# A change to a kernel

A Trainium2 kernel in raw Bass. Each change is traced through the code before it is run; then its result is given, and at the end why.

## The inputs

From the reference program:

~~~python
kernel_name = 'mk_conv_preact_d4_conv_nhwc128_r2_e324a9'
~~~

The reference program's inputs, by name, type and shape:

~~~text
x: float32 [1, 256, 256, 64]
L0_conv_mask: float32 [1, 256, 256]
L0_conv_norm_w: float32 [64]
L0_conv_norm_b: float32 [64]
L0_conv_w_left: float32 [64, 64]
L0_conv_w_right: float32 [64, 64]
L0_conv_w_lgate: float32 [64, 64]
L0_conv_w_rgate: float32 [64, 64]
L0_conv_w_ogate: float32 [64, 64]
L0_conv_onorm_w: float32 [64]
L0_conv_onorm_b: float32 [64]
L0_conv_w_out: float32 [64, 64]
L1_conv_norm_a: float32 [64]
L1_conv_norm_b: float32 [64]
L1_conv_Wl: float32 [64, 64]
L1_conv_bl: float32 [64]
L1_conv_Wr: float32 [64, 64]
L1_conv_br: float32 [64]
L1_conv_Wlg: float32 [64, 64]
L1_conv_blg: float32 [64]
L1_conv_Wrg: float32 [64, 64]
L1_conv_brg: float32 [64]
L1_conv_Wog: float32 [64, 64]
L1_conv_bog: float32 [64]
L1_conv_on_a: float32 [64]
L1_conv_on_b: float32 [64]
L1_conv_Wo: float32 [64, 64]
L1_conv_bo: float32 [64]
L2_conv_mask: float32 [1, 256, 256]
L2_conv_w_a_p: float32 [64, 64]
L2_conv_b_a_p: float32 [64]
L2_conv_w_a_g: float32 [64, 64]
L2_conv_b_a_g: float32 [64]
L2_conv_w_b_p: float32 [64, 64]
L2_conv_b_b_p: float32 [64]
L2_conv_w_b_g: float32 [64, 64]
L2_conv_b_b_g: float32 [64]
L2_conv_w_g: float32 [64, 64]
L2_conv_b_g: float32 [64]
L2_conv_w_z: float32 [64, 64]
L2_conv_b_z: float32 [64]
L2_conv_ln_in_scale: float32 [64]
L2_conv_ln_in_bias: float32 [64]
L2_conv_ln_out_scale: float32 [64]
L2_conv_ln_out_bias: float32 [64]
L3_conv_ln_in_g: float32 [64]
L3_conv_ln_in_b: float32 [64]
L3_conv_ln_out_g: float32 [64]
L3_conv_ln_out_b: float32 [64]
L3_conv_Wl: float32 [64, 64]
L3_conv_bl: float32 [64]
L3_conv_Wr: float32 [64, 64]
L3_conv_br: float32 [64]
L3_conv_Wo: float32 [64, 64]
L3_conv_bo: float32 [64]
L3_conv_Wlg: float32 [64, 64]
L3_conv_blg: float32 [64]
L3_conv_Wrg: float32 [64, 64]
L3_conv_brg: float32 [64]
L3_conv_Wog: float32 [64, 64]
L3_conv_bog: float32 [64]
~~~

## The kernel

This version passes the check below. Parts that the changes do not touch are left out, as marked.

~~~python
from contextlib import ExitStack
import concourse.bass as bass
from concourse import mybir
F32 = mybir.dt.float32
BF16 = mybir.dt.bfloat16
F16 = mybir.dt.float16
ALU = mybir.AluOpType
ACT = mybir.ActivationFunctionType
P = 128
N = 256
C = 64
HALF = 32
NT = N // P
BLK = 16
COLS = 2048
NCH = N * N // 2 // COLS
BANK = 512
EPS = 1e-5
GW = 2 * BANK
X_SCALE = 1024.0
TOKENS = N * N // 2
W_SCALE = 1024.0
CREDIT = 64
LAYERS = [
    dict(k_is_b=True, masked=True, low=True, left_a=True, gate_first=True, div=1.0),
    dict(k_is_b=False, masked=False, low=False, left_a=False, gate_first=True, div=float(N)),
# ... lines 27 to 34 stand in the diff
    def __init__(self, handle):
        self.s, self.n = handle, CREDIT
def pipeline(eng, rounds, per, *stages):
    for k in range(per):
        for run, lag in stages:
            if k >= lag:
                run(0, k - lag)
    with eng.Fori(1, rounds) as i:
        for k in range(per):
            for run, lag in stages:
                run(i if k >= lag else i - 1, (k - lag) % per)
    for k in range(max(lag for _, lag in stages)):
        for run, lag in stages:
            if k < lag:
                run(rounds - 1, per + k - lag)
def build(nc, x_in, masks, consts, params, out):
    ctx = ExitStack()
    with ctx:
        def sb(name, shape, dt=F32):
            return ctx.enter_context(nc.sbuf_tensor(name, shape, dt))
        sems = []
        def sem(name):
            s = Sem(ctx.enter_context(nc.semaphore(name)))
            sems.append(s)
            return s
        XT = nc.dram_tensor("XT", [NT, 8, P, COLS], F32).ap()
        XH = nc.dram_tensor("XH", [NT, 4, C, 8, 8, 256], F16).ap()
        XHA = nc.dram_tensor("XHA", [4, C, NT, N // 2, P], F16).ap()
        OS = nc.dram_tensor("OS", [NT, N // 16, P, 2, 256], F32).ap()
        LR = sb("LR", [P, NT, C, N])
# ... lines 65 to 67 left out
        class Arena:
            def __init__(self, at=0):
                self.at = at
            def take(self, cols):
                v = flat[:, self.at:self.at + cols]
                self.at += cols
                assert self.at <= NT * C * N
                return v
        kept0 = sb("kept0", [P, HALF * N])
# ... lines 77 to 79 left out
        squares = [sb(f"squares{i}", [P, 4 * N]) for i in range(2)]
        rings = [[sb(f"{name}s", [P, 2 * BANK])[:, :], square[:, :]] for name, square in zip(("sig", "msg"), squares)]
        sig, msg = ([v[:, i * 256:(i + 1) * 256].rearrange("p (c m) -> p c m", c=C) for v in ring for i in range(4)]
                    for ring in rings)
        sum1 = sb("sum1", [P, NT, 2 * N])
        sum2 = sb("sum2", [P, NT, 2 * N])
        mask_sb = sb("mask_sb", [P, NT, N])
        kst = sb("kst", [P, K_END])
        prms = [sb(f"prm{i}", [P, W_END]) for i in range(2)]
        halves_of_w = [[sb(f"w{name}{i}", [P, 320], F16) for name in ("high", "low")] for i in range(2)]
        wogs = [[sb(f"wog{i}{part}", [P, P], F16) for part in range(2)] for i in range(2)]
        cen = sb("cen", [P, P])
        wout_cs = [sb(f"wout_c{i}", [P, P]) for i in range(2)]
        small = sb("small", [P, 16])
        stats = sb("stats", [P, 4 * NCH, 6])
        squares_out = sb("squares_out", [P, COLS], BF16)
        shift = small[:, 15:16]
        unscales = [small[:, i:i + 1] for i in (11, 13)]
        bias_cs = [small[:, i:i + 1] for i in (12, 14)]
        ones1 = sb("ones1", [1, P])
        ident_low = sb("ident_low", [P, P], BF16)
# ... lines 101 to 106 stand in the diff
        loaded = [sem(f"loaded{i}") for i in range(3)]
        landed = [sem(f"landed{i}") for i in range(4)]
        loaded_xh = [sem(f"loaded_xh{i}") for i in range(4)]
        loaded_xt = [sem(f"loaded_xt{i}") for i in range(4)]
        stored = [sem(f"stored{i}") for i in range(4)]
        prep = sem("prep")
        step = sem("step")
        enter_paired = sem("enter_paired")
        enter_turned = sem("enter_turned")
        enter_copied = sem("enter_copied")
# ... lines 117 to 128 stand in the diff
        gates_masked = sem("gates_masked")
        gate_masked_v = sem("gate_masked_v")
        products_ready = sem("products_ready")
        contracted = sem("contracted")
        copied = sem("copied")
        copied_v = sem("copied_v")
        channel_sums = sem("channel_sums")
        sums_taken = sem("sums_taken")
        squares_ready = sem("squares_ready")
# ... lines 138 to 159 left out
        K = lambda c, rows=P: kst[0:rows, c:c + P]
        def vector_of(number):
            return lambda i, rows=P: prms[number % 2][0:rows, W_VEC + i:W_VEC + i + 1]
# ... lines 163 to 178 left out
        def store_xh(sp, n, part, buf, k_is_b, stored_):
            ut, vb = n // 8, n % 8
            blocks = slice(0, 4, 3) if part == 0 else slice(1, 3)
            for w in range(2):
                rows = buf[C * w:C * w + C, :].rearrange("p (s f) -> p s f", s=2)
                if k_is_b:
                    to = XH[ut, blocks, :, vb, 4 * w:4 * w + 4, :].rearrange("s c g f -> c s (g f)")
                else:
                    to = XHA[blocks, :, ut, 16 * vb + 8 * w:16 * vb + 8 * w + 8, :].rearrange("s c j a -> c s (j a)")
                sp.dma_start(to, rows).then_inc(stored_.s, 16)
# ... lines 189 to 202 left out
        def fold(number):
# ... lines 204 to 207 left out
            most, scale = small[:, 8:9], small[:, 10:11]
# ... lines 209 to 219 left out
            def project_pe(pe):
                pe.wait_ge(folded.s, folded.n + (6 if late else 5))
                for cols, drop, blast_, last_ in ((slice(0, 256), K(K_DROP, C), blast, K(K_LAST, 1)),
# ... lines 223 to 225 left out
                    last = pe.matmul(projected_w[:, cols], last_, prm[0:1, W_BIAS:W_BIAS + 320][:, cols],
                                     start=False, stop=True)
                last.then_inc(weights.s, 1)
# ... lines 229 to 231 left out
            def turn_pe(pe):
                pe.wait_ge(weights.s, weights.n + 4)
                pe.transpose(most_row, most, K(K_IDENT)).then_inc(weights.s, 1)
# ... lines 235 to 240 left out
            def start(dve):
                dve.tensor_scalar(wfold, w_cat, vec(V_NW, C), None, ALU.mult).then_inc(folded.s, 1)
                dve.tensor_scalar(blast, K(K_LAST, C), vec(V_NB, C), None, ALU.mult).then_inc(folded.s, 1)
                dve.tensor_scalar(by_row(blast_gate), by_channel(K(K_LAST, C)), vec(V_NB, C), None, ALU.mult) \
                    .then_inc(folded.s, 1)
                dve.tensor_copy(by_row(drop_gate), by_channel(K(K_DROP, C))).then_inc(folded.s, 1)
                dve.tensor_copy(by_row(last_gate), by_channel(K(K_LAST, C))).then_inc(folded.s, 1)
                if late:
                    dve.tensor_scalar(wout_w, w_out, vec(V_OW), None, ALU.mult).then_inc(folded.s, 1)
# ... lines 250 to 255 left out
            def row(dve):
                if late:
                    dve.wait_ge(late_folded.s, late_folded.n + 1)
                    dve.tensor_copy(wout_c[:, :], centered_w).then_inc(late_folded.s, 1)
                    dve.tensor_tensor(bias_c, biased_w, vec(V_BO), ALU.add).then_inc(late_folded.s, 1)
                dve.wait_ge(weights.s, weights.n + 5)
                dve.reduce_max(small[0:1, 9:10], most_row, mybir.AxisListType.X).then_inc(weights.s, 1)
            def rest(dve):
# ... lines 264 to 267 left out
                dve.reciprocal(scale, most).then_inc(weights.s, 1)
                dve.wait_ge(weights.s, weights.n + 9)
                dve.tensor_scalar(most, scale, X_SCALE, None, ALU.mult).then_inc(weights.s, 1)
                dve.tensor_scalar(wproj, wproj, scale, None, ALU.mult).then_inc(weights.s, 1)
# ... lines 272 to 277 left out
                for part, w in enumerate((whigh, wlow)):
                    dve.tensor_tensor(wog[part][:, :].rearrange("p (s h) -> p h s", s=2),
                                      w[:, 256:320].unsqueeze(2).broadcast_to([P, C, 2]),
                                      kst[:, K_SIDE:K_SIDE + 2].unsqueeze(1).broadcast_to([P, C, 2]),
                                      ALU.mult).then_inc(weights.s, 1)
            return project_pe, turn_pe, spread_pe, on_act, start, copy, greatest, row, rest
# ... lines 284 to 287 left out
        ar = Arena(6 * COLS)
        e_n = xt_chunks[0:2] + [ar.take(COLS) for _ in range(2)]
        e_x = [ar.take(COLS) for _ in range(2)]
# ... lines 291 to 301 left out
        with nc.Block() as block:
# ... lines 303 to 306 left out
                for s in sems:
                    sp.sem_inc(s.s, CREDIT)
            @block.scalar
            def _(act):
                act.dma_start(kst[:, :], consts).then_inc(prep.s, 16)
                load_parameters(act, 0)
            @block.vector
            def _(dve):
# ... lines 315 to 320 stand in the diff
            def _(sp):
                for n in range(4, NCH):
                    sp.wait_ge(enter_paired.s, enter_paired.n + n - 3)
                    load_x(sp, n % 4, (n // 8, n % 8))
                for h in range(2):
                    sp.wait_ge(stored[h].s, stored[h].n + 64)
                for h in range(2):
                    sp.wait_ge(enter_paired.s, enter_paired.n + NCH - 3 + h)
                    load_xt_chunk(sp, h, h)
            @block.tensor
            def _(pe):
                def turn(t):
                    n, q = divmod(t, 4)
# ... lines 334 to 336 left out
                    for j in range(4):
                        last = pe.transpose(bank(t % 6).rearrange("p (g j r) -> p g j r", g=8, j=4)[:, :, j, :],
                                            e_x[n % 2][:, (4 * q + j) * P:(4 * q + j + 1) * P], K(K_IDENT))
                    last.then_inc(enter_turned.s, 1)
# ... lines 341 to 350 left out
            def _(act):
                def copy(t):
                    n, q = divmod(t, 4)
                    h = n % 2
                    if q == 0 and n < FROM_DRAM:
                        act.wait_ge(stored[h].s, stored[h].n + 16 * (n // 2))
# ... lines 357 to 360 left out
                    if q == 3 and n < FROM_DRAM:
                        act.wait_ge(enter_copied.s, enter_copied.n + t + 1)
                        act.dma_start(pair_chunk(XT, n // 8, n % 8), e_t[h]).then_inc(stored[h].s, 16)
# ... lines 364 to 399 left out
        def prepare(number, layer):
            mean, var = small[:, 0:1], small[:, 1:2]
            dev, second, logarithm, a, b, cb = (small[:, i:i + 1] for i in range(2, 8))
            from_sums, sum_of_x = number > 0, LAYERS[number - 1]["gate_first"]
            total, squared_total = small[:, 8:9], small[:, 9:10]
            with nc.Block() as block:
                @block.tensor
                def _(pe):
                    pe.wait_ge(step.s, step.n + 1)
                    pe.matmul(bank(0)[:, 0:1], K(K_GROUP), mean, start=True, stop=True).then_inc(step.s, 1)
                    pe.wait_ge(step.s, step.n + 4)
                    pe.matmul(bank(1)[:, 0:1], K(K_GROUP), second, start=True, stop=True).then_inc(step.s, 1)
                    pe.wait_ge(step.s, step.n + 8)
                    pe.matmul(bank(2)[:, 0:1], K(K_CENTER), b, start=True, stop=True).then_inc(step.s, 1)
                @block.scalar
                def _(act):
                    act.preload_act_table_set("natural_log_exp_and_others")
                    act.wait_ge(step.s, step.n + 5)
                    act.activation(logarithm, bank(1)[:, 0:1], ACT.Ln, bias=eps1[:, :]).then_inc(step.s, 1)
                    act.wait_ge(step.s, step.n + 6)
                    act.activation(a, logarithm, ACT.Exp, scale=-0.5).then_inc(step.s, 1)
                @block.vector
                def _(dve):
                    if from_sums:
# ... lines 424 to 428 left out
                        if sum_of_x:
                            dve.tensor_scalar(mean, total, 1.0 / TOKENS, None, ALU.mult).then_inc(step.s, 1)
                            dve.tensor_scalar(dev, total, 1.0 / TOKENS, shift, ALU.mult, ALU.add) \
                                .then_inc(summed_up.s, 1)
                        else:
                            dve.tensor_scalar(mean, total, 1.0 / TOKENS, shift, ALU.mult, ALU.subtract) \
                                .then_inc(step.s, 1)
                            dve.tensor_scalar(dev, total, 1.0 / TOKENS, None, ALU.mult).then_inc(summed_up.s, 1)
                        dve.wait_ge(summed_up.s, summed_up.n + 3)
                        dve.scalar_tensor_tensor(second, dev, -1.0, dev, ALU.mult, ALU.mult).then_inc(summed_up.s, 1)
                        dve.wait_ge(summed_up.s, summed_up.n + 4)
                        dve.scalar_tensor_tensor(var, squared_total, 1.0 / TOKENS, second, ALU.mult, ALU.add) \
# ... lines 441 to 447 left out
                    dve.scalar_tensor_tensor(second, dev, dev, var, ALU.mult, ALU.add).then_inc(step.s, 1)
                    dve.wait_ge(step.s, step.n + 7)
                    dve.tensor_scalar(b, bank(0)[:, 0:1], a, -1.0, ALU.mult, ALU.mult).then_inc(step.s, 1)
                    dve.tensor_scalar(cen[:, :], K(K_CENTER), a, None, ALU.mult).then_inc(step.s, 1)
                    dve.wait_ge(step.s, step.n + 10)
                    dve.tensor_copy(cb, bank(2)[:, 0:1]).then_inc(step.s, 1)
                    dve.tensor_scalar(shift, mean, -1.0, None, ALU.mult)
            advance((step, 11))
            if from_sums:
                advance((summed_up, 5))
        def norm(block, number, layer):
            ar = Arena(6 * COLS)
# ... lines 460 to 470 stand in the diff
                    sp.wait_ge(lows_ready.s, lows_ready.n + 2 * n + 2)
                    sp.sem_inc(tick.s, 1)
                    for part, v in enumerate((high[h], low[h])):
                        store_xh(sp, n, part, v, k_is_b, stored[h])
                for h in range(4):
                    sp.wait_ge(stored[h].s, stored[h].n)
                def store_entered(c):
                    sp.dma_start(pair_chunk(XT, c // 8, c % 8), entered(c)).then_inc(stored[2].s, 16)
                load_xt_chunk(sp, 2, 2)
                for n in range(NCH - 1):
                    if n + 3 < from_dram:
                        sp.wait_ge(centered.s, centered.n + 2 * n + 2)
# ... lines 483 to 487 left out
                for h in range(2):
                    sp.wait_ge(stored[h].s, stored[h].n + per * (4 if k_is_b else 5))
                load_xh_chunk(sp, 0, 0, k_is_b)
                store(NCH - 2, 0)
                load_xh_chunk(sp, 1, 1, k_is_b)
                store(NCH - 1, 1)
            @block.tensor
            def _(pe):
                def center(t):
                    n, u = divmod(t, 2)
# ... lines 498 to 508 stand in the diff
                            else:
                                cols = x[rows, :].rearrange("p (g j r) -> p j g r", g=8, j=16)[
# ... lines 511 to 565 stand in the diff
                for t in range(tiles + 1):
                    if t < tiles:
                        scale(t)
# ... lines 569 to 576 stand in the diff
            whigh, wlow = halves_of_w[number % 2]
            dest = LRb if layer["low"] else LR
            unscale = unscales[number % 2]
            by_vector, by_pool = (1, 5), (0, 2, 3, 4, 6, 7)
            each = 2 if masked else 1
            wide_gate = [v[:, u * BANK:(u + 1) * BANK].rearrange("p (c s m) -> p c s m", s=2, m=4)
                         for v in rings[0] for u in range(2)]
            def where(n, g):
                return g // 4, 16 * n + 4 * (g % 4)
            def both_sides(q):
                return banks[q][:, :].rearrange("p (s m c) -> p c s m", s=2, m=4)
            @block.sync
            def _(sp):
                if half == 1:
                    sp.wait_ge(stored[1].s, stored[1].n)
                    sp.wait_ge(summed.s, summed.n)
                for h in range(4 if half == 1 and layer["low"] else 2, 4):
                    load_xh_chunk(sp, h, h, k_is_b)
                if half == 0:
                    for h in range(3):
                        sp.wait_ge(stored[h].s, stored[h].n)
# ... lines 598 to 604 left out
            def _(pe):
                if half == 0:
                    pe.wait_ge(normed.s, normed.n)
                    pe.wait_ge(logged.s, logged.n)
# ... lines 609 to 618 left out
                with pe.Fori(0, NCH // 4) as i:
                    for h in range(4):
                        pe.wait_ge(landed[h].s, landed[h].n + 32 * i + 32)
                        if masked:
                            for g in range(8):
                                pe.wait_ge(products_ready.s, products_ready.n + 32 * i + 8 * h + g - 7)
                                for j in range(4):
                                    for part, w in enumerate((whigh, wlow)):
                                        last = pe.matmul(bank(g)[:, j * P:(j + 1) * P],
                                                         tokens(h, g // 4, g % 4, j, slice(0, P)),
                                                         w[:, half * P:(half + 1) * P], start=part == 0, stop=part == 1)
                                last.then_inc(projected.s, 1)
                            continue
                        for two in range(2):
# ... lines 633 to 638 left out
                            for q in (2 * two, 2 * two + 1):
                                for s, j in sides_last:
                                    rows = slice(C * s, C * s + C)
                                    last = pe.matmul(bank(2 * q + s)[:, j * P:(j + 1) * P], tokens(h, s, q, j, rows),
                                                     wlow[rows, half * P:(half + 1) * P], start=False, stop=j == 3)
                                    if (s, j) == (1, 3):
                                        last.then_inc(projected.s, 1)
            @block.scalar
            def _(act):
                if half == 0:
                    act.preload_act_table_set("sigmoid_and_others")
                if masked:
                    with act.Fori(0, NCH // 4) as i:
                        for h in range(4):
                            for g in range(8):
# ... lines 654 to 657 left out
                                if g in by_vector:
                                    act.wait_ge(gate_masked_v.s, gate_masked_v.n + 2 * (4 * i + h) + by_vector.index(g) - 1)
                                else:
                                    act.wait_ge(gates_masked.s, gates_masked.n + 6 * (4 * i + h) + by_pool.index(g) - 5)
                                act.activation(sig[g], bank(g).rearrange("p (m c) -> p c m", m=4)[:, C:, :],
                                               ACT.Sigmoid, scale=unscale).then_inc(gates_ready.s, 1)
                else:
                    with act.Fori(0, NCH // 4) as i:
                        for h in range(4):
                            for q in range(4):
# ... lines 668 to 672 left out
                                act.activation(wide_gate[q], both_sides(q)[:, C:, :, :],
                                               ACT.Sigmoid, scale=unscale).then_inc(gates_ready.s, 1)
            if masked:
                @block.gpsimd
                def _(pool):
                    with pool.Fori(0, NCH // 4) as i:
                        for h in range(4):
                            for g in by_pool:
# ... lines 681 to 686 left out
                                pool.tensor_tensor(msg[g], sig[g],
                                                   mask_sb[:, kt, bass.ds(m, 4)].unsqueeze(1).broadcast_to([P, C, 4]),
                                                   ALU.mult).then_inc(gates_masked.s, 1)
            @block.vector
            def _(dve):
                if half == 0:
                    dve.wait_ge(stored[0].s, stored[0].n)
                    dve.wait_ge(stored[2].s, stored[2].n)
                    dve.wait_ge(lows_ready.s, lows_ready.n)
                if masked:
                    with dve.Fori(0, NCH // 4) as i:
                        for h in range(4):
                            for g in range(8):
                                group = 32 * i + 8 * h + g
                                kt, m = where(4 * i + h, g)
                                if g + 1 in by_vector:
# ... lines 703 to 705 left out
                                    dve.tensor_tensor(msg[g + 1], sig[g + 1],
                                                      mask_sb[:, kt_v, bass.ds(m_v, 4)].unsqueeze(1).broadcast_to([P, C, 4]),
                                                      ALU.mult).then_inc(gate_masked_v.s, 1)
                                if g in by_vector:
                                    dve.wait_ge(gate_masked_v.s, gate_masked_v.n + 2 * (4 * i + h) + by_vector.index(g) + 1)
                                else:
                                    dve.wait_ge(gates_masked.s, gates_masked.n + 6 * (4 * i + h) + by_pool.index(g) + 1)
# ... lines 713 to 716 left out
                else:
                    with dve.Fori(0, NCH // 4) as i:
                        for h in range(4):
                            for q in range(4):
# ... lines 721 to 723 left out
                                dve.scalar_tensor_tensor(dest[:, q // 2, :, :].rearrange("p c (s r) -> p c s r", s=2)
                                                         [:, :, :, bass.ds(m, 4)],
                                                         both_sides(q)[:, 0:C, :, :], unscale, wide_gate[q],
                                                         ALU.mult, ALU.mult).then_inc(products_ready.s, 1)
# ... lines 728 to 736 left out
        class Homes:
            def __init__(self, number):
                layer = LAYERS[number]
                low, end, gate_first = layer["low"], number == len(LAYERS) - 1, layer["gate_first"]
# ... lines 741 to 778 left out
        def contract(block, number, layer):
# ... lines 780 to 789 left out
            def _(pe):
                pe.wait_ge(products_ready.s, products_ready.n)
                for e, (piece, g) in enumerate(parts):
# ... lines 793 to 801 left out
                    for c in range(4):
                        ch = 16 * cq + 4 * g + c
                        for kt in range(NT):
                            last = pe.matmul(banks[e % 3][:, c * N:(c + 1) * N],
                                             src[:, kt, off_a + ch, ut * P:(ut + 1) * P],
                                             src[:, kt, off_b + ch, :], start=kt == 0, stop=kt == NT - 1)
                    last.then_inc(contracted.s, 1)
            @block.scalar
            def _(act):
                for e, (piece, g) in enumerate(parts):
                    if more and e == 6:
                        fold_act(act)
                    if piece >= 2 and g == 0:
                        act.wait_ge(stored[piece % 2].s, stored[piece % 2].n + 16)
# ... lines 816 to 823 left out
                    act.activation(squares[e % 2][:, :].rearrange("p (c v r) -> p c v r", c=4, r=16),
                                   by_channel[piece % 2][:, 4 * g:4 * g + 4, :, :],
                                   ACT.Square).then_inc(squares_ready.s, 1)
# ... lines 827 to 883 left out
        def contract_low(block, number, layer, half):
# ... lines 885 to 896 left out
            def _(pe):
                def sum_channels(e):
# ... lines 899 to 903 left out
                    for two in range(2):
                        last = pe.matmul(by_channels(bank(4 + ut)), ident_low[:, :], result(e)[:, 2 * two:2 * two + 2, :],
# ... lines 906 to 908 left out
                for e, (ut, g) in enumerate(parts):
# ... lines 910 to 919 left out
                    for c in range(4):
                        for kt in range(NT):
                            last = pe.matmul(banks[e % 2][:, c * N:(c + 1) * N],
# ... lines 923 to 1026 left out
        def contract_kept(block, number, layer):
# ... lines 1028 to 1032 left out
            def _(pe):
                pe.wait_ge(products_ready.s, products_ready.n)
                for e, (ut, g) in enumerate(parts):
                    if e >= 3:
                        pe.wait_ge(copied.s, copied.n + e - 2)
                    for c in range(4):
                        for kt in range(NT):
                            last = pe.matmul(banks[e % 3][:, c * N:(c + 1) * N],
# ... lines 1041 to 1142 left out
        def root(act, ut, made=6):
            s2, log = sum2[:, ut, 0:N], sum2[:, ut, N:2 * N]
            n = moment.n + 8 * ut
            act.wait_ge(moment.s, n + made)
            act.activation(log, s2, ACT.Ln, bias=epso[:, :]).then_inc(moment.s, 1)
            act.wait_ge(moment.s, n + made + 1)
            act.activation(s2, log, ACT.Exp, scale=-0.5).then_inc(moment.s, 1)
# ... lines 1150 to 1155 left out
        def normalize_chunk(dve, layer, homes, c):
            ut, vb = at(c)
            by, op, done = (sum1, ALU.subtract, mean_off) if layer["gate_first"] else (sum2, ALU.mult, normalized)
            to = wide(homes.nrm[c % len(homes.nrm)])
            low = layer["low"]
# ... lines 1161 to 1166 left out
            dve.tensor_tensor(to[:, :, HALF:C, :], of_chunk(1), token(by, c, HALF), op).then_inc(done.s, 1)
        def finish(block, number, layer):
            low, gate_first, end, homes = layer["low"], layer["gate_first"], number == len(LAYERS) - 1, Homes(number)
# ... lines 1170 to 1182 left out
            tiles, SECOND, MOMENTS, AHEAD = 4 * NCH, 25, 9, 1 if gate_first else 0
# ... lines 1184 to 1188 left out
            def _(sp):
                def store(c):
                    ut, vb = at(c)
                    if end:
                        sp.wait_ge(tokens_ready.s, tokens_ready.n + 4 * c + 4)
                        sp.dma_start(out_nat[ut, :, :, vb * 1024:(vb + 1) * 1024],
                                     nat[c % 2].rearrange("p (s f) -> p s f", s=2)).then_inc(stored[c % 4].s, 16)
                    else:
                        sp.wait_ge(x_ready.s, x_ready.n + 4 * c + 4)
                        sp.dma_start(pair_chunk(XT, ut, vb), x_of(c)).then_inc(stored[c % 4].s, 16)
                for c in range(NCH + 2):
# ... lines 1200 to 1213 left out
                    if not end and c >= 2 and c + 2 < NCH:
                        sp.wait_ge(stored[(c - 2) % 4].s, stored[(c - 2) % 4].n + 16 * ((c - 2) // 4) + 16)
                        sp.wait_ge(stats_taken.s, stats_taken.n + c - 1)
                        load_xt(sp, homes, c + 2)
                if not end:
                    for h in range(2):
                        sp.wait_ge(stored[h].s, stored[h].n + 16)
                    sp.wait_ge(turned.s, turned.n + tiles - 4)
# ... lines 1222 to 1224 left out
                if end:
                    for h in range(4):
                        sp.wait_ge(stored[h].s, stored[h].n + 4 * NCH)
            @block.tensor
            def _(pe):
                def turn(t):
# ... lines 1231 to 1240 left out
                    for j in range(4):
                        last = pe.transpose(by_token(turn_bank(t))[:, :, j, :],
                                            n_t[c % len(nrm)][:, :, 4 * q + j], K(K_IDENT))
                    last.then_inc(turned.s, 1)
                def out_gate(t):
# ... lines 1246 to 1249 left out
                    for w, part in ((0, 0), (0, 1), (1, 0)):
                        x = xh[c % len(xh)][part]
                        last = pe.matmul(bank(2 + t % 2), wog[w][:, :], pair_cols(x, q) if k_is_b else by_b(x, q),
                                         start=(w, part) == (0, 0), stop=w == 1)
                    last.then_inc(gate_projected.s, 1)
# ... lines 1255 to 1259 left out
                def turn_back(t):
                    pe.wait_ge(x_ready.s, x_ready.n + t + 1)
                    pe.wait_ge(tokens_ready.s, tokens_ready.n + t - 1)
                    for j in range(4):
                        last = pe.transpose(bank(t % 2)[:, j * P:(j + 1) * P],
                                            homes.xo[:, (4 * (t % 4) + j) * P:(4 * (t % 4) + j + 1) * P], K(K_IDENT))
                    last.then_inc(turned_back.s, 1)
# ... lines 1267 to 1275 left out
            def _(act):
                def scale_shift(t):
                    act.wait_ge(turned.s, turned.n + t + 1)
                    if gate_first:
                        act.activation(turn_bank(t), turn_bank(t), ACT.Identity, bias=vec(V_OB),
                                       scale=vec(V_OW)).then_inc(scaled.s, 1)
# ... lines 1282 to 1284 left out
                def sigmoid(t):
                    act.wait_ge(gate_projected.s, gate_projected.n + t + 1)
                    act.wait_ge(gated_ready.s, gated_ready.n + t - 3)
                    act.activation(og[t % 4], bank(2 + t % 2), ACT.Sigmoid, scale=unscale).then_inc(gate_ready.s, 1)
                def back(t):
                    c, q = divmod(t, 4)
                    if q == 0 and c >= 2:
                        act.wait_ge(stored[(c - 2) % 4].s, stored[(c - 2) % 4].n + 16 * ((c - 2) // 4) + 16)
# ... lines 1293 to 1296 left out
                def square(t):
                    c, q = divmod(t, 4)
                    if c == NCH - 1:
                        act.wait_ge(x_ready.s, x_ready.n + t + 1)
                        act.wait_ge(stats_taken.s, stats_taken.n + c + q)
                        act.activation(pair_cols(squares_out[:, :], q), pair_cols(x_of(c), q), ACT.Square, bias=shift,
                                       accum_out=stats[:, c + q, 1:2]).then_inc(stats_taken.s, 1)
                    elif q == 3:
                        act.wait_ge(x_ready.s, x_ready.n + t + 1)
                        act.wait_ge(stats_taken.s, stats_taken.n + c)
                        act.activation(squares_out[:, :], x_of(c), ACT.Square, bias=shift,
                                       accum_out=stats[:, c, 1:2]).then_inc(stats_taken.s, 1)
# ... lines 1309 to 1320 left out
            def _(pool):
                def normalize(k):
# ... lines 1323 to 1326 left out
                    pool.tensor_tensor(v, v, token(sum2, c, C), ALU.mult).then_inc(normalized.s, 1)
                def add(t):
# ... lines 1329 to 1334 left out
                    pool.tensor_tensor(by_b(x_of(c), q) if end else by_token_cols(x_of(c), q),
                                       by_token(gated[t % 4]), by_token_cols(xi[c % len(xi)], q),
                                       ALU.add).then_inc(x_ready.s, 1)
# ... lines 1338 to 1345 left out
            def _(dve):
# ... lines 1347 to 1357 left out
                def gate(t):
# ... lines 1359 to 1361 left out
                    dve.tensor_tensor(gated[t % 4], turn_bank(t), og[t % 4], ALU.mult).then_inc(gated_ready.s, 1)
                def add(t):
# ... lines 1364 to 1380 left out
                else:
                    unrolled(tiles, (normalize, 0), (gate_late, GL))
            for h in range(4):
                advance((landed[h], 0 if low else 4 * NCH), (loaded_xh[h], 8 * NCH), (loaded_xt[h], 4 * NCH),
                        (stored[h], 4 * NCH))
# ... lines 1386 to 1394 left out
        for number, layer in enumerate(LAYERS):
            prepare(number, layer)
            with nc.Block() as block:
                norm(block, number, layer)
                project(block, number, layer, 0)
                if layer["low"]:
# ... lines 1401 to 1404 left out
                if layer["low"]:
                    contract_low(block, number, layer, 1)
                else:
                    contract_kept(block, number, layer)
                finish(block, number, layer)
def constants():
    import numpy as np
    k = np.zeros((P, K_END), np.float32)
    same_side = np.arange(P)[:, None] // C == np.arange(P)[None, :] // C
# ... lines 1414 to 1420 stand in the diff
    k[:, K_LAST:K_LAST + P] = 1 / C
    k[:, K_SIDE:K_SIDE + 2] = np.arange(P)[:, None] % 2 == np.arange(2)[None, :]
    return k
def pack(wl, wr, wlg, wrg, wog, wo, biases, nw, nb, ow, ob, bo):
    import numpy as np
    p = np.zeros((P, W_END), np.float32)
    order = [(m, h) for h in range(2) for m in range(4)]
    mats, vecs = [wl, wr, wlg, wrg], biases[:4]
# ... lines 1429 to 1446 left out
def kernel(**inputs):
    import numpy as np
    import concourse.bacc as bacc
    from concourse.bass_utils import run_bass_kernel_spmd as run
    a = {k: np.asarray(v) for k, v in inputs.items()}
# ... lines 1452 to 1476 left out
~~~

## The check

Each version is built for the chip and then run in the instruction-level simulator with its race detector on. The run must end, and the outputs must be finite and agree with the reference within bounds. A version can fail by a data race, a semaphore race, a deadlock, NaN or inf, wrong values, a read of memory that it has not written, or a refusal by the build. The simulator fills memory that was never written with NaN and refuses most reads of bytes that still belong to an earlier tile. The race detector takes semaphore waits and drains, with what follows from them, as order. Queue order serves between TensorE's matmuls and transposes, except in the row-tile case below; on another engine it does not order a compute instruction's write after an earlier compute instruction's read, whatever the distance. It also counts as data races, when nothing orders them, two engines on one PSUM bank and 32-partition quadrant, reads included; two matmuls from different row tiles of one tiling mode into one bank and quadrant; and two Pool instructions in which different Q7 cores both read or both write the same 16 partitions, the cores being counted from each operand's start partition. A wait on an engine's compute instruction covers its earlier compute instructions. Most reads of SBUF or PSUM bytes last written under another tensor's name are refused, padding included.

## Change 1, to the kernel above

~~~diff
--- before.py
+++ after.py
@@ -27,8 +27,8 @@
     dict(k_is_b=True, masked=True, low=False, left_a=True, gate_first=False, div=1.0),
     dict(k_is_b=False, masked=False, low=False, left_a=True, gate_first=False, div=1.0),
 ]
-K_CENTER, K_MEAN, K_GROUP, K_IDENT, K_DROP, K_LAST, K_SIDE, K_CENTER_OUT, K_END = \
-    0, 128, 256, 384, 512, 640, 768, 770, 898
+K_CENTER, K_SPREAD, K_GROUP, K_IDENT, K_DROP, K_LAST, K_SIDE, K_CENTER_OUT, K_STAT, K_END = \
+    0, 128, 256, 384, 512, 640, 768, 770, 898, 930
 W_CAT, W_BIAS, W_OUT, W_VEC, W_END = 0, 320, 640, 768, 773
 V_NW, V_NB, V_OW, V_OB, V_BO = range(5)
 class Sem:
@@ -101,6 +101,7 @@
         eps1 = sb("eps1", [P, 1])
         epso = sb("epso", [P, 1])
         epsx = sb("epsx", [P, 1])
+        scale1 = sb("scale1", [P, 1])
         banks = [ctx.enter_context(nc.psum_tensor(f"bank{i}", [P, GW], F32)) for i in range(4)]
         def bank(i):
             return banks[i // 2][:, (i % 2) * BANK:(i % 2 + 1) * BANK]
@@ -117,12 +118,15 @@
         enter_counted = sem("enter_counted")
         late_folded = sem("late_folded")
         centered = sem("centered")
+        taken_out = sem("taken_out")
         variance = sem("variance")
+        spread = sem("spread")
         squared = sem("squared")
         logged = sem("logged")
         rooted = sem("rooted")
         normed = sem("normed")
         highs_ready = sem("highs_ready")
+        odd_highs = sem("odd_highs")
         lows_ready = sem("lows_ready")
         projected = sem("projected")
         gates_ready = sem("gates_ready")
@@ -315,6 +319,7 @@
                 dve.memset(eps1[:, :], EPS)
                 dve.memset(ones1[:, :], 1.0)
                 dve.memset(epsx[:, :], EPS / X_SCALE ** 2)
+                dve.memset(scale1[:, :], X_SCALE)
         fold_project, fold_turn, fold_spread, fold_act, fold_start, fold_copy, fold_greatest, fold_row, fold_rest = fold(0)
         with nc.Block() as block:
             @block.sync
@@ -460,11 +465,21 @@
             xa = xt_chunks
             high, low = ([ar.take(COLS // 2).bitcast(F16), v[:, :, :].rearrange("p t n -> p (t n)").bitcast(F16)]
                          for v in (sum1, sum2))
-            sq, yc, lnv, rs = ([ar.take(GW) for _ in range(k)] for k in (3, 2, 2, 3))
+            sq, yc, xc = ([ar.take(GW) for _ in range(k)] for k in (1, 2, 6))
+            sq += [squares[0][:, :], squares[1][:, :], rings[0][0]]
             yc += [obuf[1][:, i * GW:(i + 1) * GW] for i in range(2)]
+            lnv, deviations = ([v[:, i * BANK:(i + 1) * BANK] for i in range(2)] for v in (ar.take(GW), rings[1][0]))
+            spread_rs, stat_bank = banks[2], [banks[3][:, i * BANK:(i + 1) * BANK] for i in range(2)]
             from_dram = FROM_DRAM if number == 0 else NCH
             cb, k_is_b = small[:, 7:8], layer["k_is_b"]
             per, tiles = 64, 2 * NCH
+            elsewhere = list(range(3, tiles, 4))
+            own = [t for t in range(tiles) if t not in elsewhere]
+            def parts_of(t):
+                h = t // 2 % 2
+                y, to, rest = (v.rearrange("p (s f) -> p s f", s=2) for v in (yc[t % 4], high[h], low[h]))
+                to, rest = (v[:, :, t % 2 * BANK:(t % 2 + 1) * BANK] for v in (to, rest))
+                return y, to, rest
             @block.sync
             def _(sp):
                 def store(n, h):
@@ -498,11 +513,11 @@
                     h = n % 3
                     if u == 0 and n < from_dram:
                         pe.wait_ge(loaded[h].s, loaded[h].n + 16 * (n // 3) + 16)
-                    pe.wait_ge(normed.s, normed.n + t - 2)
+                    pe.wait_ge(squared.s, squared.n + t - 1)
                     for half in range(2):
                         for s in range(2):
                             rows = slice(C * s, C * s + C)
-                            to = banks[t % 3][C * half:C * half + C, s * BANK:(s + 1) * BANK]
+                            to = banks[t % 2][C * half:C * half + C, s * BANK:(s + 1) * BANK]
                             x = xa[h] if n < from_dram else entered(n)
                             if k_is_b:
                                 cols = x[rows, (2 * half + u) * BANK:(2 * half + u + 1) * BANK]
@@ -511,55 +526,93 @@
                                     :, 8 * half + 4 * u:8 * half + 4 * u + 4, :, :]
                             last = pe.matmul(to, cen[rows, rows], cols, start=True, stop=True)
                     last.then_inc(centered.s, 1)
-                def vary(t):
-                    pe.wait_ge(squared.s, squared.n + t + 1)
-                    pe.wait_ge(logged.s, logged.n + t)
+                def vary(n):
+                    pe.wait_ge(squared.s, squared.n + 2 * n + 2)
+                    pe.wait_ge(logged.s, logged.n + n - 1)
                     for u in range(2):
-                        last = pe.matmul(banks[3][:, u * BANK:(u + 1) * BANK], K(K_MEAN),
-                                         sq[t % 3][:, u * BANK:(u + 1) * BANK], start=True, stop=True)
+                        for s in range(2):
+                            q = 2 * u + s
+                            last = pe.matmul(stat_bank[n % 2][32 * q:32 * q + 32, :], kst[:, K_STAT:K_STAT + 32],
+                                             sq[(2 * n + u) % 4][:, s * BANK:(s + 1) * BANK], start=True, stop=True)
                     last.then_inc(variance.s, 1)
-                center(0)
-                center(1)
-                for t in range(tiles):
-                    vary(t)
-                    if t + 2 < tiles:
-                        center(t + 2)
+                def spread_out(t):
+                    n, u = divmod(t, 2)
+                    pe.wait_ge(rooted.s, rooted.n + n + 1)
+                    pe.wait_ge(normed.s, normed.n + t)
+                    for s in range(2):
+                        rows = slice(32 * (2 * u + s), 32 * (2 * u + s) + 32)
+                        last = pe.matmul(spread_rs[:, s * BANK:(s + 1) * BANK], kst[rows, K_SPREAD:K_SPREAD + P],
+                                         deviations[n % 2][rows, :], start=True, stop=True)
+                    last.then_inc(spread.s, 1)
+                for t in range(3):
+                    center(t)
+                for n in range(NCH):
+                    vary(n)
+                    if n >= 1:
+                        spread_out(2 * n - 1)
+                    for t in (2 * n + 3, 2 * n + 4):
+                        if t < tiles:
+                            center(t)
+                    spread_out(2 * n)
+                spread_out(tiles - 1)
             @block.scalar
             def _(act):
+                def take_out(t):
+                    act.wait_ge(centered.s, centered.n + t + 1)
+                    act.wait_ge(normed.s, normed.n + t - 5)
+                    act.activation(xc[t % 6], banks[t % 2][:, :], ACT.Identity, bias=cb).then_inc(taken_out.s, 1)
                 def square(t):
-                    act.wait_ge(centered.s, centered.n + t + 1)
-                    act.wait_ge(variance.s, variance.n + t - 2)
-                    act.activation(sq[t % 3], banks[t % 3][:, :], ACT.Square, bias=cb).then_inc(squared.s, 1)
-                def root(t):
-                    act.wait_ge(variance.s, variance.n + t + 1)
-                    act.wait_ge(rooted.s, rooted.n + t - 1)
-                    act.activation(lnv[t % 2], banks[3][:, :], ACT.Ln, bias=epsx[:, :],
+                    act.wait_ge(variance.s, variance.n + t // 2 - 1)
+                    act.activation(sq[t % 4], banks[t % 2][:, :], ACT.Square, bias=cb).then_inc(squared.s, 1)
+                def logarithm(n):
+                    act.wait_ge(variance.s, variance.n + n + 1)
+                    act.wait_ge(rooted.s, rooted.n + n - 1)
+                    act.activation(lnv[n % 2], stat_bank[n % 2], ACT.Ln, bias=epsx[:, :],
                                    scale=1.0 / X_SCALE ** 2).then_inc(logged.s, 1)
-                    act.wait_ge(logged.s, logged.n + t + 1)
-                    act.wait_ge(normed.s, normed.n + t - 2)
-                    act.activation(rs[t % 3], lnv[t % 2], ACT.Exp, scale=-0.5).then_inc(rooted.s, 1)
+                def root(n):
+                    act.wait_ge(logged.s, logged.n + n + 1)
+                    act.wait_ge(spread.s, spread.n + 2 * n - 2)
+                    act.activation(deviations[n % 2], lnv[n % 2], ACT.Exp, scale=-0.5).then_inc(rooted.s, 1)
+                def high_half(t):
+                    y, to, _ = parts_of(t)
+                    act.wait_ge(normed.s, normed.n + t + 1)
+                    act.wait_ge(stored[t // 2 % 2].s, stored[t // 2 % 2].n + per * (t // 4))
+                    act.activation(to, y, ACT.Identity, bias=scale1[:, :]).then_inc(odd_highs.s, 1)
                 for h in range(4):
                     act.wait_ge(stored[h].s, stored[h].n)
-                square(0)
-                for t in range(tiles):
-                    if t + 1 < tiles:
-                        square(t + 1)
-                    root(t)
+                for t in range(2):
+                    take_out(t)
+                    square(t)
+                for n in range(NCH):
+                    if n + 1 < NCH:
+                        take_out(2 * n + 2)
+                        square(2 * n + 2)
+                    logarithm(n)
+                    if n + 1 < NCH:
+                        take_out(2 * n + 3)
+                    root(n)
+                    if 2 * n - 1 in elsewhere:
+                        high_half(2 * n - 1)
+                    if n + 1 < NCH:
+                        square(2 * n + 3)
+                high_half(tiles - 1)
             @block.vector
             def _(dve):
                 def scale(t):
-                    dve.wait_ge(rooted.s, rooted.n + t + 1)
+                    dve.wait_ge(spread.s, spread.n + t + 1)
+                    dve.wait_ge(taken_out.s, taken_out.n + t + 1)
                     dve.wait_ge(lows_ready.s, lows_ready.n + t - 3)
-                    dve.scalar_tensor_tensor(yc[t % 4], banks[t % 3][:, :], cb, rs[t % 3], ALU.add, ALU.mult).then_inc(normed.s, 1)
+                    dve.tensor_tensor(yc[t % 4], spread_rs[:, :], xc[t % 6], ALU.mult).then_inc(normed.s, 1)
                 def halve(t):
-                    h = t // 2 % 2
-                    y, to, rest = (v.rearrange("p (s f) -> p s f", s=2) for v in (yc[t % 4], high[h], low[h]))
-                    to, rest = (v[:, :, t % 2 * BANK:(t % 2 + 1) * BANK] for v in (to, rest))
+                    y, to, rest = parts_of(t)
                     dve.wait_ge(normed.s, normed.n + t + 1)
                     if t % 2 == 0:
-                        dve.wait_ge(stored[h].s, stored[h].n + per * (t // 4))
-                    dve.tensor_scalar(to, y, X_SCALE, None, ALU.add).then_inc(highs_ready.s, 1)
-                    dve.wait_ge(highs_ready.s, highs_ready.n + t + 1)
+                        dve.wait_ge(stored[t // 2 % 2].s, stored[t // 2 % 2].n + per * (t // 4))
+                    if t in elsewhere:
+                        dve.wait_ge(odd_highs.s, odd_highs.n + elsewhere.index(t) + 1)
+                    else:
+                        dve.tensor_scalar(to, y, X_SCALE, None, ALU.add).then_inc(highs_ready.s, 1)
+                        dve.wait_ge(highs_ready.s, highs_ready.n + own.index(t) + 1)
                     dve.scalar_tensor_tensor(rest, y, X_SCALE, to, ALU.add, ALU.subtract).then_inc(lows_ready.s, 1)
                 for h in range(4):
                     dve.wait_ge(stored[h].s, stored[h].n)
@@ -569,8 +622,9 @@
                     if t > 0:
                         halve(t - 1)
             advance(*((loaded[h], 16 * len(range(h, from_dram, 3))) for h in range(3)), (stored[2], 16 * (NCH - from_dram)), (stored[0], per * NCH // 2), (stored[1], per * NCH // 2),
-                    (centered, 2 * NCH), (variance, 2 * NCH), (squared, 2 * NCH), (logged, 2 * NCH),
-                    (rooted, 2 * NCH), (normed, 2 * NCH), (highs_ready, 2 * NCH),
+                    (centered, 2 * NCH), (taken_out, 2 * NCH), (squared, 2 * NCH), (variance, NCH), (logged, NCH),
+                    (rooted, NCH), (spread, 2 * NCH), (normed, 2 * NCH), (highs_ready, len(own)),
+                    (odd_highs, len(elsewhere)),
                     (lows_ready, 2 * NCH))
         def project(block, number, layer, half):
             k_is_b, masked = layer["k_is_b"], layer["masked"]
@@ -1414,7 +1468,9 @@
     pair_of = np.arange(P) % C // 2
     k[:, K_CENTER:K_CENTER + P] = np.eye(P) - same_side / C
     k[:, K_CENTER_OUT:K_CENTER_OUT + P] = np.eye(P) - same_side / C
-    k[:, K_MEAN:K_MEAN + P] = same_side / C
+    k[:, K_SPREAD:K_SPREAD + P] = (np.arange(P)[:, None] % 32 == 0) & (np.arange(P)[None, :] < C)
+    k[:, K_SPREAD:K_SPREAD + P] += (np.arange(P)[:, None] % 32 == 16) & (np.arange(P)[None, :] >= C)
+    k[:, K_STAT:K_STAT + 32] = (np.arange(P)[:, None] // C == np.arange(32)[None, :] // 16) / C
     k[:, K_GROUP:K_GROUP + P] = (pair_of[:, None] == pair_of[None, :]) / 4
     k[:, K_IDENT:K_IDENT + P] = np.eye(P)
     k[:C, K_DROP:K_DROP + P] = (np.arange(C)[:, None] == np.arange(P)[None, :] % C) - 1 / C
~~~

### Trace

1. The diff in order.
 - Constants: `K_MEAN` becomes `K_SPREAD` (128 columns), and `K_STAT` is added at 898..929, so `K_END` is 930.
 - `scale1` [P,1], and semaphores `taken_out`, `spread`, `odd_highs`; a memset of `scale1` to 1024.
 - `norm` buffers: `sq` (4), `yc` (4), `xc` (6), `lnv`, `deviations`, `spread_rs` (banks 4, 5), `stat_bank` (banks 6, 7), `elsewhere`, `own`, `parts_of`.
 - PE: `center` on `banks[t % 2]`, `vary` per chunk, `spread_out` per tile.
 - ACT: `take_out`, `square`, `logarithm`, `root`, `high_half`. DVE: `scale`, `halve`.
 - `advance` counts; `constants()` fills.

2. Space. NCH = 65536/2/2048 = 16, tiles = 32. The arena starts at 12288; `high[0]` and `low[0]` take 2048, reaching 14336. Then come `sq` 1024, `yc` 2048, `xc` 6144 and `lnv` 1024, ending at 24576 of 32768. The old code took 3+2+2+3 = 10 pieces of 1024; the new one takes 1+2+6+1 = 10. SBUF growth is 128 bytes of `kst` plus one [P,1] tensor; the full total cannot be formed because lines 65-67 and 77-79 are left out.

3. Borrowed buffers. `sq[1..3]` are `squares0`, `squares1` and `sigs`; `deviations` is `msgs`, two halves of 512. All are written by ACT before PE reads them, and no tensor changes name. Could `project` overwrite them early? Its PE waits `normed.n`; the last `normed` follows `spread`, `rooted`, `logged`, `variance` and `squared`. The sigmoid writes and Pool's `msg` writes follow `projected`. That chain covers every PE read of both rings.

4. Arithmetic. `K_STAT[p, c]` is 1/64 where p // 64 == c // 16. Partition 32q + c of `stat_bank` therefore holds the mean square of side c // 16 for q = 2u + s. `K_SPREAD` has a one at row 0 mod 32 for columns below 64, and at row 16 mod 32 for the rest. With rows 32q..32q+31, side 0's root reaches outputs 0..63 and side 1's reaches 64..127. `center` puts `half` on partitions C*half and s on a bank, and `spread_out` writes `s * BANK`: the sides match. The Ln takes var/1024² + EPS/1024², so Exp(-0.5) gives 1024/sqrt(var + EPS), as before. `xc` already contains `cb`, so the product is the former result.

5. Operands. `vary`: lhsT [128,32], rhs [128,512], out 32 partitions at 0/32/64/96, one bank. `spread_out`: lhsT [32,128] and rhs [32,512] on the same start partition, output one bank. `scale`: one PSUM input, `spread_rs`, and one SBUF input, `xc`; the Trainium skill's PSUM page allows VectorE at most one PSUM tensor. `high_half`: SBUF to fp16 SBUF, [P,2,512] on both sides. These are legal.

6. Do four `start=True` matmuls in one bank disturb each other? The PSUM page gives the zero region as the bank in the quadrants written; each q owns a different quadrant and nothing accumulates. All 128 partitions are written before Ln reads them.

7. Row tiles. Even tiles use rows 0-31 into bank 4 and 32-63 into bank 5; odd tiles use rows 64-95 and 96-127 into the same banks. Is that a row-tile conflict? `spread_out(t)` waits `normed.n + t`, so `scale(t-1)` has ended, and it waited for `spread` t. Consecutive tiles are ordered. In `center`, s fixes both row tile and bank for every t.

8. PSUM reuse. `center(2)` waits `squared` 1, that is `square(0)`, with `take_out(0)` before it on ACT, so bank pair 0 is free. `center(t)` follows `square(t-2)` generally. `vary(2)` waits `logged` 1, so bank 6 has been read. `scale` and `spread_out` alternate through `spread` and `normed`. No two engines meet on one bank.

9. SBUF reuse. `take_out(6)` waits `normed` 1, so `xc[0]` has been read. `square(4)` waits `variance` 1, so `vary(0)` has read `sq[0]` and `sq[1]`. `root(2)` waits `spread` 2, so tiles 0 and 1 of `deviations[0]` are done. `lnv` uses `rooted`. `scale(7)` waits `lows_ready` 4, so `halve(3)` has finished, which waited for `odd_highs` 1 and thus covers ACT's read of `yc[3]`.

10. First trips for deadlock. PE centers 0, 1, 2; ACT takes out and squares 0, 1. PE `vary(0)` needs `squared` 2, `center(3)` needs 2. ACT does `take_out(2)`, `square(2)`, `logarithm(0)`, `take_out(3)`, `root(0)`, `square(3)`. PE `center(4)` needs `squared` 3, `spread_out(0)` needs `rooted` 1. At n = 1, `spread_out(1)` needs `normed` 1, which `scale(0)` gives. All run.

11. Middle trip, n = 2: ACT reaches `high_half(3)`, needing `normed` 4. `scale(3)` needs `spread` 4, issued by PE after `vary(2)` with `rooted` 2 and `normed` 3; none needs `square(7)`, which ACT still holds. DVE then does `halve(2)`, `scale(4)`, `halve(3)`; the last waits for `odd_highs` 1. `take_out(2n+3)` needs `scale(2n-3)`, whose spread precedes it in PE's former trip. No cycle.

12. Does ACT's new `stored` wait close a loop? `high_half(7)` wants `stored[1]` 64, from the four DMAs of `store(1)`, gated by `lows_ready` 4, already reachable before n = 4. `store(3)` needs `lows_ready` 8, hence `halve(7)`, so no other DMA can fill the count. Part of SP's loop (483-487) is left out, though its printed load wait is only `centered`.

13. Last trip, n = 15: `vary(15)`, `spread_out(29)`, `spread_out(30)` after `rooted` 16, `spread_out(31)` after `normed` 31. ACT ends with `high_half(31)` after `normed` 32; DVE then runs `halve(31)` with index 7, so `odd_highs` 8.

14. Counts: `taken_out`, `spread`, `squared`, `normed` 32; `variance`, `logged`, `rooted` 16; `highs_ready` 24, `odd_highs` 8. `advance` states 2*NCH, NCH, `len(own)` and `len(elsewhere)`, equal. Negative offsets reach at most -5, within CREDIT 64.

15. A store of `high` waits only `lows_ready`. For tile 3 ACT's write reaches it through DVE's `odd_highs` wait, and for own tiles through `highs_ready`. Remaining uses of `K_MEAN` in left-out lines cannot be seen.

16. No fault was found. The riskiest new access is ACT's write into `high[1]` at tiles 3, 7, ..., 31; its `stored` wait and DVE's `dve.wait_ge(odd_highs.s, odd_highs.n + elsewhere.index(t) + 1)` close it. The forecast is a pass, with left-out lines and the space total as the residue.

Verdict before the run: it passes the check (chance of passing: 84 in 100).

### Result

The version passed the check. It also gave the right result on a Trainium2 chip.

## Why change 1 passed

A near version failed with a data race:

~~~text
RaceCondition: Single-core race (core 0)
WRITE(sum1) without proper synchronization with prior op READ(sum1) that updates stored1 to 144, but this WRITE only waited on stored1 >= 128. The prior op is SDMA packets on HWDGE queue of SP (qSPDynamicHW) engines 0,1,2,3,4,5,6,7,8,9,10,11,12,13,14,15 (#26 on engine 0).
Prior Instruction I-981 :  SP DMACopy out=[dt.float16@XH_set+2048:[[16384, 64], [3145728, 2], [1, 1024]]] in=[dt.float16@sum1_set:[[2048, 64], [1024, 2], [1, 1024]]] queue=qSPDynamicHW mode=Copy oob_is_err=True cce_op=AluOpType.bypass single_packet=False ant_dge_precooked=False  update:S[stored1]+=16
[cut]
~~~

From that version to this one:

~~~diff
--- before.py
+++ after.py
@@ -577,4 +577,5 @@
                     y, to, _ = parts_of(t)
                     act.wait_ge(normed.s, normed.n + t + 1)
+                    act.wait_ge(stored[t // 2 % 2].s, stored[t // 2 % 2].n + per * (t // 4))
                     act.activation(to, y, ACT.Identity, bias=scale1[:, :]).then_inc(odd_highs.s, 1)
                 for h in range(4):
~~~

The easiest place to break is ACT's `high_half`, which took the fp16 `high` write of tiles 3, 7, ..., 31 away from DVE. All eight fall in `high[1]`, a view of `sum1` that SP's `store_xh` DMAs read.

The line that keeps it right is `act.wait_ge(stored[t // 2 % 2].s, stored[t // 2 % 2].n + per * (t // 4))`. At t = 7 it asks for 64 more, the four DMAs of chunk 1.

Without it the message shows a write to `sum1` that had waited only for `stored1` >= 128, against a DMA whose read of `sum1` raises it to 144. The output offset 2048 and the 64 rows fit chunk 1's first DMA. The printed part does not name the writer; likely it is `high_half(7)`, whose missing bound would be 192.

DVE's own wait does not serve. `high_half(7)` waits for `scale(7)`, and DVE issues `scale(7)` before `halve(6)`, where the `t % 2 == 0` wait on `stored` stands. Reaching `lows_ready` 4 lets SP issue the store but does not show that its read ended. The rule comes from the message and the check: a compute write over bytes a DMA reads needs a wait on that DMA's semaphore, or other waits and drains from which the end of its read follows. In the earlier kernel both halves were DVE's, after that wait.

The trace in hindsight. The forecast was right. Steps 12 and 16 decided it: step 16 names ACT's write into `high[1]` and its `stored` wait, and step 12 counts the four DMAs, 64, that the wait needs at tile 7. Step 12 tests that wait for a cycle and for another DMA filling its count; the trace does not show that DVE's wait in `halve(6)` comes too late, which the near version's run shows. Steps 2, 12 and 15 left doubts on unprinted lines: the space total, part of SP's loop and further uses of `K_MEAN`. The pass settles all three for this build and this check, and the separate chip run gave the right result.

To carry over. When some tiles of a buffer's write move to another engine, check that the new writer itself waits for the DMAs that read the slot's former contents, or that its other waits do not stop short of the old writer's wait.
